# A change to a kernel

A Trainium2 kernel in raw Bass. Each change is traced through the code before it is run; then its result is given, and at the end why.

## The inputs

The reference program's inputs, by name, type and shape:

~~~text
x: float32 [32, 128, 128]
ctx_1024: float32 [32, 128, 128]
g_xattn: float32 [1]
g_ffn: float32 [1]
L0_xattn_Wq: float32 [128, 128]
L0_xattn_bq: float32 [128]
L0_xattn_Wk: float32 [128, 128]
L0_xattn_bk: float32 [128]
L0_xattn_Wv: float32 [128, 128]
L0_xattn_bv: float32 [128]
L0_xattn_Wc: float32 [128, 128]
L0_xattn_bc: float32 [128]
L0_ffn_W_fc: float32 [512, 128]
L0_ffn_W_proj: float32 [128, 512]
~~~

## The kernel

This version passes the check below.

~~~python
from contextlib import ExitStack
import concourse.bass as bass
from concourse import mybir
ALU = mybir.AluOpType
ACT = mybir.ActivationFunctionType
AX_X = mybir.AxisListType.X
F32 = mybir.dt.float32
BF16 = mybir.dt.bfloat16
B = 32
T = 128
D = 128
H = 16
ND = D // H
FF = 4 * D
EPS = 1e-5
SCALE = float(ND) ** -0.5
MASKED = -1e30
BETA = 0.9
THRESHOLD = 1.0
STEPS = 5
PG = 4
NPG = B // PG
G = 2
NG = B // G
HALF = T // 2
PAIRS = H // 2
U = 3
LOWS = PAIRS // 2
TILES = 4
BANKS = 4
PARTS = 3
TURN = PARTS * ND
ROWS = 96
STACK_INC = 16 * 2 * PARTS
SPIKE_OPS = 1 + 2 * (STEPS - 1)
VP = 32
assert PARTS * TURN <= ROWS
def gated_block_kernel(nc, x, ctxT, w_qkv, vectors, w_late, out):
    with ExitStack() as ctx:
        def sb(name, shape, dt=F32):
            return ctx.enter_context(nc.sbuf_tensor(name, shape, dt))
        def pb(name):
            return ctx.enter_context(nc.psum_tensor(name, [128, 512], F32))
        def sem(name):
            return ctx.enter_context(nc.semaphore(name))
        qkv_sb = sb("qkv_sb", [D, 3 * D + 2])
        wk, wq, wv = (qkv_sb[:, i * D:(i + 1) * D] for i in range(3))
        bk_col, bq_col = (qkv_sb[:, 3 * D + i:3 * D + i + 1] for i in range(2))
        late_sb = sb("late_sb", [128, D + FF + FF])
        wc, wfc = late_sb[:, 0:D], late_sb[:, D:D + FF]
        wproj = late_sb[:, D + FF:].rearrange("p (c d) -> p c d", d=D)
        vectors_sb = sb("vectors_sb", [128, 2 * D + 2])
        bv_row, bc_row, gates = vectors_sb[:, 0:D], vectors_sb[:, D:2 * D], vectors_sb[:, 2 * D:]
        bq_scaled = sb("bq_scaled", [D, 1])
        tanh_gates = sb("tanh_gates", [128, 2])
        spike_gain = sb("spike_gain", [128, 1])
        ident = sb("ident", [128, 128])
        ident_bf = sb("ident_bf", [128, 128], BF16)
        low_mask = sb("low_mask", [T, LOWS * T], BF16)
        high_mask = sb("high_mask", [T, PAIRS * HALF], BF16)
        head_here = sb("head_here", [T, 2, 2])
        minus_half = sb("minus_half", [128, PG])
        eps = sb("eps", [128, PG])
        zero_col = sb("zero_col", [128, 1])
        idle = sb("idle", [128, 1])
        x_all = sb("x_all", [T, B, D])
        v_all = sb("v_all", [T, B, D])
        ctx_t = sb("ctx_t", [D, 2, PG * T])
        stats1 = sb("stats1", [T, PG, 6])
        moments1 = sb("moments1", [T, 2, PG, 2])
        var_eps1 = sb("var_eps1", [T, PG])
        rstd1 = sb("rstd1", [T, 2, PG])
        xn1 = sb("xn1", [T, PG, D])
        xn1_t = sb("xn1_t", [D, PG * T])
        q_parts = sb("q_parts", [D, PARTS, B * T], BF16)
        k_parts = sb("k_parts", [D, PARTS, B * T], BF16)
        q_full = sb("q_full", [D, 2, PG * T])
        k_full = sb("k_full", [D, 2, PG * T])
        q_rest = sb("q_rest", [D, PG * T])
        k_rest = sb("k_rest", [D, PG * T])
        q_stack = [sb(f"q_stack{i}", [ROWS, H, G * T], BF16) for i in range(2)]
        k_stack = [sb(f"k_stack{i}", [ROWS, H, G * T], BF16) for i in range(2)]
        probs = [sb(f"probs{i}", [T, PAIRS * (T + HALF)]) for i in range(2)]
        neg_max = sb("neg_max", [T, 2, H])
        row_sum = sb("row_sum", [T, 2, H])
        inv_row = sb("inv_row", [T, H])
        inv_sum = sb("inv_sum", [T, 2, PAIRS, 2])
        v_pad = [sb(f"v_pad{i}", [T, 2 * PAIRS * VP + VP // 2]) for i in range(2)]
        attn_t = sb("attn_t", [D, T])
        stats2 = sb("stats2", [T, 6])
        moments2 = sb("moments2", [T, 2])
        var_eps2 = sb("var_eps2", [T, 1])
        rstd2 = sb("rstd2", [T, 1])
        centred = sb("centred", [T, D])
        xn2 = sb("xn2", [T, 2, D])
        xn2_t = sb("xn2_t", [D, G * T])
        relu = sb("relu", [128, 2, 2 * G * T])
        hidden = sb("hidden", [128, 2, 2 * G * T])
        y_t = sb("y_t", [D, G * T])
        mem = [y_t] + [sb(f"mem{t}", [D, G * T]) for t in range(1, STEPS)]
        charge = sb("charge", [D, G * T])
        spikes = [sb(f"spikes{i}", [D, STEPS, G * T], BF16) for i in range(2)]
        q_dram = nc.dram_tensor("q_dram", [PARTS, D, B * T], BF16).ap()
        k_dram = nc.dram_tensor("k_dram", [2 * PARTS - 1, D, B * T], BF16).ap()
        bank = [pb(f"bank{i}") for i in range(8)]
        k_ps, q_ps, v_ps, t_ps = bank[0:2], bank[2:4], bank[4:6], bank[6:8]
        s_ps = bank[0:BANKS]
        o_ps = bank[4][:, 0:T]
        y_ps = bank[4][:, 128:128 + D]
        tr_ps = bank[5]
        f_ps = bank[6:8]
        count_ps = tr_ps[:, G * T:G * T + G * D]
        qkv_loaded = sem("qkv_loaded")
        vectors_loaded = sem("vectors_loaded")
        late_loaded = sem("late_loaded")
        x_loaded = [sem(f"x_loaded{i}") for i in range(3)]
        ctx_loaded = [sem(f"ctx_loaded{i}") for i in range(2)]
        column_zeroed = sem("column_zeroed")
        k_stacks_zeroed = sem("k_stacks_zeroed")
        q_stack0_zeroed = sem("q_stack0_zeroed")
        q_stack1_zeroed = sem("q_stack1_zeroed")
        v_pad_zeroed = sem("v_pad_zeroed")
        ident_ready = sem("ident_ready")
        masks_ready = sem("masks_ready")
        filled = sem("filled")
        gates_ready = sem("gates_ready")
        gates_scaled = sem("gates_scaled")
        bq_ready = sem("bq_ready")
        stats1_done = sem("stats1_done")
        moments1_ready = sem("moments1_ready")
        var_eps1_ready = sem("var_eps1_ready")
        rstd1_ready = sem("rstd1_ready")
        xn1_ready = sem("xn1_ready")
        xn1_turned = sem("xn1_turned")
        xn1_t_ready = sem("xn1_t_ready")
        k_projected = sem("k_projected")
        q_projected = sem("q_projected")
        v_projected = sem("v_projected")
        k_full_ready = sem("k_full_ready")
        q_full_ready = sem("q_full_ready")
        v_ready = sem("v_ready")
        q_rest_ready = sem("q_rest_ready")
        q_mid_ready = sem("q_mid_ready")
        q_split = sem("q_split")
        k_rest_ready = sem("k_rest_ready")
        k_mid_ready = sem("k_mid_ready")
        k_split = sem("k_split")
        parts_stored = [sem(f"parts_stored{i}") for i in range(2)]
        stack_loaded = [sem(f"stack_loaded{i}") for i in range(2)]
        scores_ready = sem("scores_ready")
        max_ready = sem("max_ready")
        exp_done = sem("exp_done")
        inv_row_ready = sem("inv_row_ready")
        inv_ready = sem("inv_ready")
        v_pad_ready = sem("v_pad_ready")
        pv_done = sem("pv_done")
        attn_t_ready = sem("attn_t_ready")
        y_ready = sem("y_ready")
        bias_added = sem("bias_added")
        x2_ready = sem("x2_ready")
        stats2_done = sem("stats2_done")
        moments2_ready = sem("moments2_ready")
        var_eps2_ready = sem("var_eps2_ready")
        rstd2_ready = sem("rstd2_ready")
        centred_ready = sem("centred_ready")
        xn2_ready = sem("xn2_ready")
        xn2_turned = sem("xn2_turned")
        xn2_t_ready = sem("xn2_t_ready")
        fc_done = sem("fc_done")
        relu_ready = [sem(f"relu_ready{i}") for i in range(2)]
        late_relu_ready = sem("late_relu_ready")
        hidden_ready = sem("hidden_ready")
        late_hidden_ready = sem("late_hidden_ready")
        proj_done = sem("proj_done")
        spike_op_done = sem("spike_op_done")
        spikes_ready = sem("spikes_ready")
        counted = sem("counted")
        result_ready = sem("result_ready")
        stored = sem("stored")
        x_tok = x.rearrange("b t d -> t b d")
        out_tok = out.rearrange("b t d -> t b d")
        STORE_INC = 16 * 3
        def stage1(eng, body):
            body(0, 0)
            with eng.Fori(0, (NPG - 4) // 2) as t:
                body(t * 2 + 1, 1)
                body(t * 2 + 2, 2)
            for g in range(NPG - 3, NPG):
                body(g, g)
        def stage2(eng, body):
            first, tail, last = 8, B - 4, B + 7
            for s in range(first):
                body(s, s)
            with eng.Fori(0, (tail - first) // 4) as t:
                for i in range(4):
                    body(t * 4 + (first + i), first + i)
            for s in range(tail, last):
                body(s, s)
        def loads_of(g, p):
            return 16 * (g // 2 + 1) if isinstance(g, int) else (g - p) * 8 + 16
        def part(t, g, i):
            return t[:, i, bass.ds(g * (PG * T), PG * T)]
        def live(s0):
            odd = s0 % 2 == 1
            return dict(
                scores=s0 < B,
                next_scores=s0 + 1 < B,
                attend=1 <= s0 <= B,
                turn=2 <= s0 <= B + 1,
                fc=not odd and 4 <= s0 <= B + 2,
                proj=odd and 5 <= s0 <= B + 3,
                spikes_a=not odd and 6 <= s0 <= B + 4,
                spikes_b=odd and 7 <= s0 <= B + 5,
                finish=9 <= s0 <= B + 1 if odd else B + 2 <= s0 <= B + 6,
            )
        def group_of(s, s0, lag):
            if isinstance(s, int):
                return (s - lag) // 2
            return ((s - s0) // 2) + (s0 - lag) // 2
        def fc_ps(s0):
            return s_ps[0:2] if s0 >= B + 2 else f_ps
        def scores_of(u, b0):
            return s_ps[(b0 * U + u) % BANKS]
        def score_block(t, u, i):
            return t[:, i * T:(i + 1) * T] if u < 2 else t[:, i * HALF:(i + 1) * HALF]
        def blocks_of(u):
            return LOWS if u < 2 else PAIRS
        def prob(t, high, pair):
            start = PAIRS * T + pair * HALF if high else pair * T
            return t[:, start:start + (HALF if high else T)]
        def v_of(b):
            return v_all[:, b, :] if isinstance(b, int) else v_all[:, bass.ds(b, 1), :].squeeze(1)
        def seq(b):
            return x_all[:, b, :] if isinstance(b, int) else x_all[:, bass.ds(b, 1), :].squeeze(1)
        def settle(dve):
            dve.memset(idle[:], 0.0)
        block = ctx.enter_context(nc.Block())
        @block.sync
        def _(sp):
            def load_ctx(g):
                sp.dma_start(ctx_t[:, g, :], ctxT[:, g * PG * T:(g + 1) * PG * T]).then_inc(ctx_loaded[g], 16)
            def load_x(first, n, loaded):
                b = slice(first * PG, (first + n) * PG)
                sp.dma_start(x_all[:, b, :], x_tok[:, b, :]).then_inc(loaded, 16)
            def keep_parts(g, g0):
                kept = parts_stored[min(g0, 1)]
                tok = bass.ds(g * (PG * T), PG * T)
                sp.wait_ge(q_split, g + 1)
                sp.wait_ge(k_split, g + 1)
                for first, n in ((0, PARTS), (PARTS, PARTS - 1)):
                    sp.dma_start(k_dram[first:first + n, :, tok].rearrange("s r t -> r s t"),
                                 k_parts[:, 0:n, tok]).then_inc(kept, 16)
                sp.dma_start(q_dram[:, :, tok].rearrange("s r t -> r s t"), q_parts[:, :, tok]).then_inc(kept, 16)
            def stack(g, g0):
                p = g0 % 2
                if g0 >= 2:
                    sp.wait_ge(scores_ready, g * (G * U) - G * U)
                for r in range(PARTS):
                    rows = slice(r * TURN, (r + 1) * TURN)
                    for dst, dram, first in ((k_stack, k_dram, r), (q_stack, q_dram, 0)):
                        src = dram[first:first + PARTS, :, bass.ds(g * (G * T), G * T)]\
                            .rearrange("s (d h) t -> (s d) h t", h=H)
                        sp.dma_start(dst[p][rows, :, :], src).then_inc(stack_loaded[p], 16)
            load_x(0, 1, x_loaded[0])
            load_ctx(0)
            load_x(1, 1, x_loaded[1])
            load_ctx(1)
            load_x(2, NPG - 2, x_loaded[2])
            sp.dma_start(late_sb[:], w_late).then_inc(late_loaded, 16)
            keep_parts(0, 0)
            with sp.Fori(0, (NPG - 4) // 2) as t:
                for i in range(2):
                    keep_parts(t * 2 + (1 + i), 1 + i)
            sp.wait_ge(parts_stored[0], STORE_INC)
            sp.wait_ge(k_stacks_zeroed, 2)
            sp.wait_ge(q_stack0_zeroed, 1)
            stack(0, 0)
            keep_parts(NPG - 3, NPG - 3)
            sp.wait_ge(q_stack1_zeroed, 1)
            stack(1, 1)
            for g in range(NPG - 2, NPG):
                keep_parts(g, g)
            sp.wait_ge(parts_stored[1], STORE_INC * (NPG - 1))
            LAG = 5
            def store(f):
                sp.dma_start(out_tok[:, bass.ds(f * G, G), :], x_all[:, bass.ds(f * G, G), :]).then_inc(stored, 16)
            for g in range(2, LAG + 1):
                stack(g, g)
            sp.wait_ge(result_ready, 1)
            store(0)
            with sp.Fori(0, (NG - LAG - 1) // 2) as t:
                for i in range(2):
                    stack(t * 2 + (LAG + 1 + i), LAG + 1 + i)
                    sp.wait_ge(result_ready, t * 2 + (i + 2))
                    store(t * 2 + (i + 1))
            for f in range(NG - LAG, NG):
                sp.wait_ge(result_ready, f + 1)
                store(f)
            sp.wait_ge(stored, 16 * NG)
        @block.scalar
        def _(act):
            act.dma_start(qkv_sb[:], w_qkv).then_inc(qkv_loaded, 16)
            act.dma_start(vectors_sb[:], vectors.partition_broadcast(128)).then_inc(vectors_loaded, 16)
            def zero_k_stack(i):
                rows = k_stack[i][64:ROWS, :, :].rearrange("r h t -> r (h t)").bitcast(F32)
                act.activation(rows, zero_col[64:ROWS, :].to_broadcast([ROWS - 64, H * G * T // 2]), ACT.Copy)\
                    .then_inc(k_stacks_zeroed, 1)
            act.wait_ge(column_zeroed, 1)
            zero_k_stack(0)
            act.wait_ge(qkv_loaded, 16)
            act.wait_ge(vectors_loaded, 16)
            act.activation(tanh_gates[:], gates, ACT.Tanh).then_inc(gates_ready, 1)
            act.mul(bq_scaled[:], bq_col, SCALE).then_inc(bq_ready, 1)
            act.wait_ge(bq_ready, 1)
            def turn_evac(g):
                act.wait_ge(xn1_turned, g + 1)
                act.activation(xn1_t[:], t_ps[0][:], ACT.Copy).then_inc(xn1_t_ready, 1)
            def q_mid(g):
                act.wait_ge(q_rest_ready, g + 1)
                act.activation(part(q_parts, g, 1), q_rest[:], ACT.Copy).then_inc(q_mid_ready, 1)
            def body(g, g0):
                p = g0 % 2
                act.wait_ge(k_projected, g + 1)
                if g0 >= 1:
                    act.wait_ge(k_split, g - 1)
                act.activation(k_full[:, p, :], k_ps[p][:], ACT.Identity, bias=bk_col)
                act.activation(part(k_parts, g, 0), k_ps[p][:], ACT.Identity, bias=bk_col).then_inc(k_full_ready, 1)
                if g0 == 0:
                    turn_evac(0)
                    zero_k_stack(1)
                act.wait_ge(q_projected, g + 1)
                if g0 >= 1:
                    act.wait_ge(q_split, g - 1)
                act.activation(q_full[:, p, :], q_ps[p][:], ACT.Identity, bias=bq_scaled[:], scale=SCALE)
                act.activation(part(q_parts, g, 0), q_ps[p][:], ACT.Identity, bias=bq_scaled[:], scale=SCALE).then_inc(q_full_ready, 1)
                act.wait_ge(k_rest_ready, g + 1)
                act.activation(part(k_parts, g, 1), k_rest[:], ACT.Copy).then_inc(k_mid_ready, 1)
                if g0 < NPG - 1:
                    turn_evac(g + 1)
                if g0 < NPG - 1:
                    q_mid(g)
                if g0 < NPG - 2:
                    act.wait_ge(v_projected, g + 1)
                    act.dma_start(ctx_t[:, p, :], ctxT[:, bass.ds(g * (PG * T) + 2 * PG * T, PG * T)])\
                        .then_inc(ctx_loaded[p], 16)
            stage1(act, body)
            def slot(s, s0):
                on = live(s0)
                p = s0 % 2
                def exps(u):
                    act.wait_ge(max_ready, s * U + (u + 1))
                    for i in range(blocks_of(u)):
                        c = u * LOWS + i
                        e = act.activation(prob(probs[p], u == 2, c % PAIRS), score_block(scores_of(u, s0), u, i), ACT.Exp,
                                           bias=neg_max[:, p, c:c + 1], accum_out=row_sum[:, p, c:c + 1])
                    e.then_inc(exp_done, 1)
                def relus(half):
                    f = group_of(s, s0, 4 + p)
                    act.wait_ge(fc_done, f * 2 + (half + 1))
                    if s0 >= B + 2:
                        act.wait_ge(late_hidden_ready, s0 - B - 1)
                    elif s0 >= 7:
                        act.wait_ge(hidden_ready, f * 2 + (half - 1))
                    act.activation(relu[:, half, :], fc_ps(s0)[half][:], ACT.Relu)\
                        .then_inc(late_relu_ready if s0 >= B else relu_ready[0], 1)
                    if s0 >= B:
                        act.wait_ge(late_relu_ready, s0 - B + 1)
                        act.wait_ge(proj_done, f)
                        act.activation(hidden[:, half, :], relu[:, half, :], ACT.Square).then_inc(late_hidden_ready, 1)
                def turn_evac(lag):
                    f = group_of(s, s0, lag)
                    act.wait_ge(xn2_turned, f * G + G)
                    if s0 - lag >= G:
                        act.wait_ge(fc_done, f * 2)
                    act.activation(xn2_t[:], tr_ps[:, 0:G * T], ACT.Copy).then_inc(xn2_t_ready, 1)
                if on["scores"]:
                    if s0 >= 2:
                        act.wait_ge(pv_done, s - 1)
                        act.wait_ge(inv_row_ready, s - 1)
                    exps(0)
                    if s0 == 0:
                        q_mid(NPG - 1)
                if on["proj"]:
                    if s0 < B:
                        relus(0)
                    else:
                        relus(1)
                if on["scores"]:
                    exps(1)
                if on["fc"] and s0 <= B:
                    turn_evac(4)
                if on["scores"]:
                    exps(2)
                if on["fc"] and s0 >= B:
                    relus(0)
                if s0 == B + 1:
                    turn_evac(3)
            stage2(act, slot)
        @block.gpsimd
        def _(pool):
            pool.memset(zero_col[:], 0.0).then_inc(column_zeroed, 1)
            pool.memset(ident[:], 0.0)
            pool.memset(ident_bf[:], 0.0)
            pool.memset(minus_half[:], -0.5)
            pool.memset(eps[:], EPS)
            pool.memset(low_mask[:], 0.0)
            pool.memset(high_mask[:], 0.0).then_inc(filled, 1)
            pool.wait_ge(filled, 1)
            for t in (ident, ident_bf):
                last = pool.affine_select(out=t[:], in_=t[:], compare_op=ALU.not_equal, fill=1.0, base=0,
                                          pattern=[[-1, 128]], channel_multiplier=1)
            last.then_inc(ident_ready, 1)
            for t in v_pad:
                last = pool.memset(t[:], 0.0)
            last.then_inc(v_pad_zeroed, 1)
            def rstd1_of(g, g0):
                if g0 >= 1:
                    pool.wait_ge(rstd1_ready, g)
                if g0 >= 2:
                    pool.wait_ge(xn1_ready, g - 1)
                pool.wait_ge(moments1_ready, g + 1)
                pool.tensor_tensor(var_eps1[:], moments1[:, g0 % 2, :, 1], eps[:], ALU.add).then_inc(var_eps1_ready, 1)
                pool.wait_ge(var_eps1_ready, g + 1)
                pool.tensor_tensor(rstd1[:, g0 % 2, :], var_eps1[:], minus_half[:], ALU.pow).then_inc(rstd1_ready, 1)
            rstd1_of(0, 0)
            for first_step in (True, False):
                rows, base = (T, HALF) if first_step else (HALF, 0)
                for t, w in ((low_mask, T), (high_mask, HALF)):
                    m = t[0:rows, :].rearrange("p (j q) -> p j q", q=w)
                    f = pool.affine_select(out=m, in_=m, compare_op=ALU.is_ge, fill=MASKED, base=base,
                                           pattern=[[0, m.shape[1]], [1, w]], channel_multiplier=-1)
                if first_step:
                    f.then_inc(filled, 1)
                    pool.wait_ge(filled, 2)
                else:
                    f.then_inc(masks_ready, 1)
            rstd1_of(1, 1)
            def body(g, g0):
                p = g0 % 2
                if 0 < g0 < NPG - 2:
                    rstd1_of(g + 2, g0 + 2)
                pool.wait_ge(k_full_ready, g + 1)
                if g0 >= 1:
                    pool.wait_ge(k_split, g)
                pool.tensor_tensor(k_rest[:], k_full[:, p, :], part(k_parts, g, 0), ALU.subtract).then_inc(k_rest_ready, 1)
                if g0 == 0:
                    pool.memset(q_stack[0][:].rearrange("r h t -> r (h t)").bitcast(F32), 0.0).then_inc(q_stack0_zeroed, 1)
                    rstd1_of(2, 2)
                pool.wait_ge(k_mid_ready, g + 1)
                pool.tensor_tensor(part(k_parts, g, 2), k_rest[:], part(k_parts, g, 1), ALU.subtract).then_inc(k_split, 1)
            stage1(pool, body)
            def slot(s, s0):
                on = live(s0)
                p = s0 % 2
                if on["attend"]:
                    pool.wait_ge(inv_row_ready, s)
                    if s0 >= 2:
                        pool.wait_ge(v_pad_ready, s - 1)
                    pool.tensor_tensor(inv_sum[:], inv_row[:].rearrange("p (l r) -> p l r", l=2).unsqueeze(3)
                                       .to_broadcast([T, 2, PAIRS, 2]),
                                       head_here[:].unsqueeze(2).to_broadcast([T, 2, PAIRS, 2]), ALU.mult).then_inc(inv_ready, 1)
                    pool.wait_ge(inv_ready, s)
                    if s0 >= 3:
                        pool.wait_ge(pv_done, s - 2)
                    for high in range(2):
                        dst = v_pad[1 - p][:, high * PAIRS * VP:(high + 1) * PAIRS * VP]\
                            .rearrange("p (r c) -> p r c", c=VP)[:, :, VP // 2:].rearrange("p r (a d) -> p r a d", a=2)
                        vp = pool.tensor_tensor(dst, v_of(s - 1).rearrange("p (r a d) -> p r a d", a=2, d=ND),
                                                inv_sum[:, high, :, :].unsqueeze(3).to_broadcast([T, PAIRS, 2, ND]), ALU.mult)
                    vp.then_inc(v_pad_ready, 1)
                def square(half):
                    f = group_of(s, s0, 5)
                    pool.wait_ge(relu_ready[half], f + 1)
                    if s0 >= 7 and half == 0:
                        pool.wait_ge(proj_done, f)
                    pool.tensor_tensor(hidden[:, half, :], relu[:, half, :], relu[:, half, :], ALU.mult)\
                        .then_inc(hidden_ready, 1)
                if on["proj"] and s0 <= B:
                    square(0)
                if on["proj"] and s0 <= B:
                    square(1)
                if on["turn"]:
                    if s0 >= 3:
                        pool.wait_ge(xn2_ready, s - 2)
                    pool.wait_ge(moments2_ready, s - 1)
                    pool.tensor_tensor(var_eps2[:], moments2[:, 1:2], eps[:, 0:1], ALU.add).then_inc(var_eps2_ready, 1)
                    pool.wait_ge(var_eps2_ready, s - 1)
                    pool.tensor_tensor(rstd2[:], var_eps2[:], minus_half[:, 0:1], ALU.pow).then_inc(rstd2_ready, 1)
                    pool.tensor_tensor(centred[:], seq(s - 2), moments2[:, 0:1].to_broadcast([T, D]), ALU.subtract)\
                        .then_inc(centred_ready, 1)
                    pool.wait_ge(centred_ready, s - 1)
                    if s0 >= 4:
                        pool.wait_ge(xn2_turned, s - 3)
                    pool.wait_ge(rstd2_ready, s - 1)
                    pool.tensor_tensor(xn2[:, p, :], centred[:], rstd2[:].to_broadcast([T, D]), ALU.mult).then_inc(xn2_ready, 1)
                if on["scores"]:
                    if s0 == 0:
                        pool.wait_ge(gates_scaled, 2)
                        pool.wait_ge(xn1_ready, NPG)
                    pool.tensor_tensor(seq(s), seq(s), bc_row, ALU.add).then_inc(bias_added, 1)
            stage2(pool, slot)
        @block.tensor
        def _(pe):
            pe.wait_ge(qkv_loaded, 16)
            def turn(g):
                pe.wait_ge(xn1_ready, g + 1)
                for i in range(PG):
                    t = pe.transpose(t_ps[0][:, i * T:(i + 1) * T], xn1[:, i, :], ident[:])
                t.then_inc(xn1_turned, 1)
            def body(g, g0):
                p = g0 % 2
                pe.wait_ge(ctx_loaded[p], loads_of(g, p))
                if g0 >= 1:
                    pe.wait_ge(k_full_ready, g - 1)
                pe.matmul(k_ps[p][:], wk, ctx_t[:, p, :], start=True, stop=True).then_inc(k_projected, 1)
                if g0 == 0:
                    pe.wait_ge(ident_ready, 1)
                    turn(0)
                pe.wait_ge(xn1_t_ready, g + 1)
                if g0 >= 1:
                    pe.wait_ge(q_full_ready, g - 1)
                pe.matmul(q_ps[p][:], wq, xn1_t[:], start=True, stop=True).then_inc(q_projected, 1)
                if g0 == 0:
                    turn(1)
                if g0 >= 1:
                    pe.wait_ge(v_ready, g - 1)
                for i in range(PG):
                    for half in range(2):
                        for head, rows in ((0, half), (1, 1 - half)):
                            dst = v_ps[p][rows * HALF:(rows + 1) * HALF, i * D:(i + 1) * D]
                            m = pe.matmul(dst.rearrange("p (r a d) -> p r a d", a=2, d=ND)[:, :, head, :],
                                          ctx_t[:, p, i * T + half * HALF:i * T + (half + 1) * HALF],
                                          wv.rearrange("k (r a d) -> k r a d", a=2, d=ND)[:, :, head, :],
                                          start=True, stop=True)
                m.then_inc(v_projected, 1)
                if 0 < g0 < NPG - 1:
                    turn(g + 1)
            stage1(pe, body)
            def scores(u, b, b0):
                buf, i = (b0 // G) % 2, b0 % G
                at = i * T
                if u == 0 and i == 0:
                    pe.wait_ge(stack_loaded[buf], ((b - b0) // 4 + (b0 // 4 + 1)) * STACK_INC)
                if b0 * U + u >= BANKS:
                    pe.wait_ge(exp_done, b * U + (u + 1 - BANKS))
                ps = scores_of(u, b0)
                pe.matmul(ps[:], ident_bf[:], (low_mask if u < 2 else high_mask)[:], start=True, stop=False)
                for i in range(blocks_of(u)):
                    pair = (u * LOWS + i) % PAIRS
                    keys = (0, HALF) if u < 2 else (HALF, T)
                    for rows in range(2):
                        h = pair * 2 + (rows if u < 2 else 1 - rows)
                        m = pe.matmul(score_block(ps, u, i)[rows * HALF:(rows + 1) * HALF, :],
                                      k_stack[buf][:, h, at + keys[0]:at + keys[1]],
                                      q_stack[buf][:, h, at + keys[0]:at + T],
                                      start=False, stop=(i == blocks_of(u) - 1))
                m.then_inc(scores_ready, 1)
            pe.wait_ge(masks_ready, 1)
            pe.wait_ge(k_stacks_zeroed, 2)
            pe.wait_ge(q_stack0_zeroed, 1)
            pe.wait_ge(q_stack1_zeroed, 1)
            pe.wait_ge(k_full_ready, NPG)
            scores(0, 0, 0)
            scores(1, 0, 0)
            pe.wait_ge(q_full_ready, NPG)
            pe.wait_ge(v_ready, NPG)
            scores(2, 0, 0)
            scores(0, 1, 1)
            pe.wait_ge(late_loaded, 16)
            def slot(s, s0):
                on = live(s0)
                p = s0 % 2
                def attend(high):
                    if not high:
                        pe.wait_ge(v_pad_ready, s)
                        if s0 >= 2:
                            pe.wait_ge(x2_ready, s - 1)
                    for place in range(2):
                        for tile in range(TILES):
                            pair = place * TILES + tile
                            at = (high * PAIRS + pair) * VP + (0 if place else VP // 2)
                            m = pe.matmul(o_ps[32 * tile:32 * tile + 32, high * HALF:], v_pad[1 - p][:, at:at + 32],
                                          prob(probs[1 - p], high, pair), start=(not high and place == 0),
                                          stop=(high == 1 and place == 1))
                    if high:
                        m.then_inc(pv_done, 1)
                def fc(c):
                    f = group_of(s, s0, 4)
                    if c == 0:
                        pe.wait_ge(xn2_t_ready, f + 1)
                        if s0 == B + 2:
                            pe.wait_ge(exp_done, B * U)
                        elif s0 >= 6:
                            pe.wait_ge(spike_op_done, f * SPIKE_OPS + (1 - SPIKE_OPS))
                    if c == 2 and 6 <= s0 <= B:
                        pe.wait_ge(relu_ready[1], f)
                    m = pe.matmul(fc_ps(s0)[c // 2][:, (c % 2) * G * T:(c % 2 + 1) * G * T],
                                  wfc[:, c * 128:(c + 1) * 128], xn2_t[:], start=True, stop=True)
                    if c % 2 == 1:
                        m.then_inc(fc_done, 1)
                def proj(c):
                    f = group_of(s, s0, 5)
                    if s0 == B + 3:
                        if c == 0:
                            pe.wait_ge(spike_op_done, f * SPIKE_OPS + (1 - SPIKE_OPS))
                    if s0 > B:
                        if c % 2 == 0:
                            pe.wait_ge(late_hidden_ready, s0 - B + c // 2)
                    elif c % 2 == 0:
                        pe.wait_ge(hidden_ready, f * 2 + (c // 2 + 1))
                    m = pe.matmul(f_ps[0][:, 0:G * T], wproj[:, c, :], hidden[:, c // 2, (c % 2) * G * T:(c % 2 + 1) * G * T],
                                  start=(c == 0), stop=(c == FF // 128 - 1))
                    if c == FF // 128 - 1:
                        m.then_inc(proj_done, 1)
                def ffn(first):
                    for c in range(first, first + 2):
                        if on["fc"]:
                            fc(c)
                        if on["proj"]:
                            proj(c)
                def count():
                    f = group_of(s, s0, 9 if p else 8)
                    if s0 <= B + 2:
                        pe.wait_ge(xn2_t_ready, group_of(s, s0, 5 if p else 4) + 1)
                    if s0 >= 11:
                        pe.wait_ge(result_ready, f)
                    buf = spikes[(s0 - (9 if p else 8)) // 2 % 2]
                    for t in range(STEPS):
                        if t in (0, STEPS - 1):
                            pe.wait_ge(spikes_ready, f * STEPS + (t + 1 if t else STEPS - 1))
                        for i in range(G):
                            m = pe.matmul(count_ps[:, i * D:(i + 1) * D], buf[:, t, i * T:(i + 1) * T], ident_bf[:],
                                          start=(t == 0 and i == 0), stop=(t == STEPS - 1 and i == G - 1))
                    m.then_inc(counted, 1)
                def turn_x2():
                    pe.wait_ge(xn2_ready, s - 1)
                    if p == 0 and s0 >= 4:
                        pe.wait_ge(xn2_t_ready, group_of(s, s0, 2))
                    if p == 1 and s0 >= 9:
                        pe.wait_ge(result_ready, group_of(s, s0, 9) + 1)
                    pe.transpose(tr_ps[:, p * T:(p + 1) * T], xn2[:, p, :], ident[:]).then_inc(xn2_turned, 1)
                if s0 < B + 2 and on["finish"]:
                    count()
                if s0 >= B:
                    ffn(0)
                if on["attend"]:
                    attend(0)
                if on["attend"]:
                    attend(1)
                if on["next_scores"]:
                    scores(1, s + 1, s0 + 1)
                if s0 < B:
                    ffn(0)
                if on["attend"]:
                    pe.wait_ge(attn_t_ready, s)
                    pe.matmul(y_ps, attn_t[:], wc, start=True, stop=True).then_inc(y_ready, 1)
                if on["next_scores"]:
                    scores(2, s + 1, s0 + 1)
                if on["turn"] and (s0 < B - 1 or s0 == B):
                    turn_x2()
                if s0 + 2 < B:
                    scores(0, s + 2, s0 + 2)
                ffn(2)
                if s0 in (B - 1, B + 1):
                    turn_x2()
                if s0 >= B + 2 and on["finish"]:
                    count()
            stage2(pe, slot)
        @block.vector
        def _(dve):
            def moments_of(g, g0):
                if g0 >= 1:
                    dve.wait_ge(moments1_ready, g)
                dve.wait_ge(x_loaded[min(g0, 2)], 16)
                settle(dve)
                for i in range(PG):
                    st = dve.bn_stats(stats1[:, i, :], x_all[:, bass.ds(g * PG + i, 1), :].squeeze(1)
                                      if not isinstance(g, int) else x_all[:, g * PG + i, :])
                st.then_inc(stats1_done, 1)
                if g0 >= 2:
                    dve.wait_ge(rstd1_ready, g - 1)
                dve.wait_ge(stats1_done, g + 1)
                settle(dve)
                for i in range(PG):
                    ag = dve.bn_aggr(moments1[:, g0 % 2, i, :], stats1[:, i, :])
                ag.then_inc(moments1_ready, 1)
            def normalise(g, g0):
                dve.wait_ge(moments1_ready, g + 1)
                dve.wait_ge(rstd1_ready, g + 1)
                if g0 >= 1:
                    dve.wait_ge(xn1_turned, g)
                for i in range(PG):
                    xs = x_all[:, g * PG + i, :] if isinstance(g, int) else x_all[:, bass.ds(g * PG + i, 1), :].squeeze(1)
                    n = dve.tensor_scalar(xn1[:, i, :], xs, moments1[:, g0 % 2, i, 0:1],
                                          rstd1[:, g0 % 2, i:i + 1], ALU.subtract, ALU.mult)
                n.then_inc(xn1_ready, 1)
            dve.memset(q_stack[1][64:ROWS, :, :].rearrange("r h t -> r (h t)").bitcast(F32), 0.0).then_inc(q_stack1_zeroed, 1)
            for rows in range(2):
                here = head_here[rows * HALF:(rows + 1) * HALF, :, :].rearrange("p l a -> p (l a)")
                dve.memset(here[:, 0:4:3], 1.0 - rows)
                dve.memset(here[:, 1:3], float(rows))
            moments_of(0, 0)
            normalise(0, 0)
            moments_of(1, 1)
            dve.wait_ge(vectors_loaded, 16)
            dve.wait_ge(gates_ready, 1)
            dve.tensor_scalar(spike_gain[:], tanh_gates[:, 1:2], 1.0 / STEPS, None, ALU.mult).then_inc(gates_scaled, 1)
            dve.tensor_scalar(bc_row, bc_row, tanh_gates[:, 0:1], None, ALU.mult).then_inc(gates_scaled, 1)
            def maxes(u, b, b0):
                dve.wait_ge(scores_ready, b * U + (u + 1))
                if u == 0 and b0 >= 2:
                    dve.wait_ge(exp_done, b * U - U)
                n = blocks_of(u)
                dve.tensor_reduce(neg_max[:, b0 % 2, u * LOWS:u * LOWS + n],
                                  scores_of(u, b0)[:].rearrange("p (j q) -> p j q", j=n), AX_X, ALU.max, negate=True).then_inc(max_ready, 1)
            def q_last(g):
                dve.wait_ge(q_mid_ready, g + 1)
                dve.tensor_tensor(part(q_parts, g, 2), q_rest[:], part(q_parts, g, 1), ALU.subtract).then_inc(q_split, 1)
            bv_b = bv_row.unsqueeze(1).to_broadcast([T, PG, D])
            def body(g, g0):
                p = g0 % 2
                if g0 < NPG - 1:
                    normalise(g + 1, g0 + 1)
                if g0 == 0:
                    moments_of(2, 2)
                elif g0 < NPG - 3:
                    moments_of(g + 3, g0 + 3)
                if g0 == NPG - 1:
                    maxes(0, 0, 0)
                dve.wait_ge(q_full_ready, g + 1)
                if g0 >= 1:
                    dve.wait_ge(q_split, g)
                dve.tensor_tensor(q_rest[:], q_full[:, p, :], part(q_parts, g, 0), ALU.subtract).then_inc(q_rest_ready, 1)
                if g0 == 0:
                    moments_of(3, 3)
                dve.wait_ge(v_projected, g + 1)
                dve.tensor_tensor(v_all[:, bass.ds(g * PG, PG), :], v_ps[p][:].rearrange("p (b d) -> p b d", b=PG), bv_b,
                                  ALU.add).then_inc(v_ready, 1)
                if g0 == NPG - 1:
                    maxes(1, 0, 0)
                if g0 < NPG - 1:
                    q_last(g)
            stage1(dve, body)
            dve.wait_ge(v_ready, NPG)
            dve.wait_ge(v_pad_zeroed, 1)
            dve.wait_ge(gates_scaled, 2)
            def slot(s, s0):
                on = live(s0)
                p = s0 % 2
                spiking = on["spikes_a"] or on["spikes_b"]
                ffn_group = group_of(s, s0, 6 + p) if spiking else None
                def spikes_of(t):
                    f = ffn_group
                    if t == 0 and s0 >= 10:
                        dve.wait_ge(counted, f - 1)
                    if t == STEPS - 1:
                        dve.wait_ge(spike_op_done, f * SPIKE_OPS + SPIKE_OPS)
                    dve.tensor_scalar(spikes[(s0 - 6 - p) // 2 % 2][:, t, :], mem[t][:], THRESHOLD, None, ALU.is_gt)\
                        .then_inc(spikes_ready, 1)
                def spike_op(n):
                    f = ffn_group
                    if n == 0:
                        dve.wait_ge(proj_done, f + 1)
                        if s0 >= 8:
                            dve.wait_ge(spike_op_done, f * SPIKE_OPS)
                        op = dve.tensor_copy(y_t[:], f_ps[0][:, 0:G * T])
                    else:
                        before, after = mem[(n - 1) // 2], mem[(n + 1) // 2]
                        dve.wait_ge(spike_op_done, f * SPIKE_OPS + n)
                        if n % 2:
                            op = dve.scalar_tensor_tensor(out=charge[:], in0=before[:], scalar=BETA, in1=y_t[:],
                                                          op0=ALU.mult, op1=ALU.add)
                        else:
                            op = dve.scalar_tensor_tensor(out=mem[n // 2][:], in0=before[:], scalar=THRESHOLD,
                                                          in1=charge[:], op0=ALU.is_gt, op1=ALU.subtract, reverse1=True)
                    op.then_inc(spike_op_done, 1)
                    if n % 2:
                        spikes_of(n // 2)
                def evacuate_attn():
                    dve.wait_ge(pv_done, s)
                    if s0 >= 2:
                        dve.wait_ge(y_ready, s - 1)
                    dve.tensor_copy(attn_t[:], o_ps).then_inc(attn_t_ready, 1)
                def x2_of(b):
                    dve.wait_ge(y_ready, b + 1)
                    dve.wait_ge(bias_added, b + 1)
                    dve.scalar_tensor_tensor(out=seq(b), in0=y_ps, scalar=tanh_gates[:, 0:1], in1=seq(b),
                                             op0=ALU.mult, op1=ALU.add).then_inc(x2_ready, 1)
                def result():
                    f = group_of(s, s0, 9 if p else 8)
                    dve.wait_ge(counted, f + 1)
                    xs = x_all[:, bass.ds(f * G, G), :]
                    dve.scalar_tensor_tensor(out=xs, in0=count_ps.rearrange("p (b d) -> p b d", b=G), scalar=spike_gain[:],
                                             in1=xs, op0=ALU.mult, op1=ALU.add).then_inc(result_ready, 1)
                first_op = 1 if on["spikes_a"] else 5
                if on["attend"]:
                    dve.wait_ge(exp_done, s * U)
                    if s0 >= 2:
                        dve.wait_ge(inv_ready, s - 1)
                    dve.reciprocal(inv_row[:], row_sum[:, 1 - p, :]).then_inc(inv_row_ready, 1)
                if s0 == B + 1:
                    spike_op(first_op)
                if on["turn"]:
                    x2_of(s - 2)
                if on["scores"]:
                    maxes(2, s, s0)
                if on["next_scores"]:
                    maxes(0, s + 1, s0 + 1)
                if on["turn"]:
                    if s0 >= 3:
                        dve.wait_ge(moments2_ready, s - 2)
                    dve.wait_ge(x2_ready, s - 1)
                    settle(dve)
                    dve.bn_stats(stats2[:], seq(s - 2)).then_inc(stats2_done, 1)
                if on["proj"] and s0 < B:
                    f = group_of(s, s0, 5)
                    dve.wait_ge(fc_done, f * 2 + 2)
                    if s0 >= 7:
                        dve.wait_ge(hidden_ready, f * 2)
                    dve.tensor_scalar(relu[:, 1, :], f_ps[1][:], 0.0, None, ALU.max).then_inc(relu_ready[1], 1)
                if on["spikes_a"]:
                    spike_op(0)
                if on["turn"]:
                    if s0 >= 3:
                        dve.wait_ge(centred_ready, s - 2)
                        dve.wait_ge(rstd2_ready, s - 2)
                    dve.wait_ge(stats2_done, s - 1)
                    settle(dve)
                    dve.bn_aggr(moments2[:], stats2[:]).then_inc(moments2_ready, 1)
                if spiking and s0 != B + 1:
                    spike_op(first_op)
                if on["finish"] and s0 < B:
                    result()
                if spiking:
                    spike_op(first_op + 1)
                if s0 == 0:
                    q_last(NPG - 1)
                if on["attend"] and s0 < B:
                    evacuate_attn()
                if on["next_scores"]:
                    maxes(1, s + 1, s0 + 1)
                if spiking:
                    spike_op(first_op + 2)
                if spiking:
                    spike_op(first_op + 3)
                if on["spikes_b"]:
                    spikes_of(STEPS - 1)
                if s0 == B:
                    evacuate_attn()
                if on["finish"] and s0 > B:
                    result()
            stage2(dve, slot)
_OUT = ((B, T, D), "float32")
def kernel(x, ctx_1024, g_xattn, g_ffn, L0_xattn_Wq, L0_xattn_bq, L0_xattn_Wk, L0_xattn_bk, L0_xattn_Wv,
           L0_xattn_bv, L0_xattn_Wc, L0_xattn_bc, L0_ffn_W_fc, L0_ffn_W_proj):
    import numpy as np
    import concourse.bacc as bacc
    from concourse.bass_utils import run_bass_kernel_spmd
    def t(a):
        return np.ascontiguousarray(np.asarray(a).T)
    def by_dim(a):
        return np.ascontiguousarray(np.asarray(a).reshape(H, ND, -1).transpose(1, 0, 2).reshape(D, -1))
    wc_rows = t(L0_xattn_Wc).reshape(2, TILES, 2 * ND, D).transpose(1, 0, 2, 3).reshape(D, D)
    w_proj = t(L0_ffn_W_proj).reshape(FF // 128, 128, D).transpose(1, 0, 2).reshape(128, FF)
    laid_out = dict(
        x=np.ascontiguousarray(x),
        ctxT=np.ascontiguousarray(np.asarray(ctx_1024).reshape(B * T, D).T),
        w_qkv=np.concatenate([t(by_dim(L0_xattn_Wk)), t(by_dim(L0_xattn_Wq)), t(L0_xattn_Wv),
                              by_dim(L0_xattn_bk), by_dim(L0_xattn_bq)], axis=1),
        vectors=np.concatenate([np.asarray(a) for a in (L0_xattn_bv, L0_xattn_bc, g_xattn, g_ffn)]),
        w_late=np.concatenate([wc_rows, t(L0_ffn_W_fc), w_proj], axis=1),
    )
    nc = bacc.Bacc("TRN2", target_bir_lowering=False, num_devices=1)
    arrays, args = {}, []
    for name, a in laid_out.items():
        arrays[f"in_{name}"] = a
        args.append(nc.dram_tensor(f"in_{name}", a.shape, mybir.dt.from_np(a.dtype), kind="ExternalInput").ap())
    args.append(nc.dram_tensor("out_0", _OUT[0], mybir.dt.from_np(np.dtype(_OUT[1])), kind="ExternalOutput").ap())
    gated_block_kernel(nc, *args)
    r = run_bass_kernel_spmd(nc, [arrays], core_ids=[0])
    return r.results[0]["out_0"]
~~~

## The check

Each version is built for the chip and then run in the instruction-level simulator with its race detector on. The run must end, and the outputs must be finite and agree with the reference within bounds. A version can fail by a data race, a semaphore race, a deadlock, NaN or inf, wrong values, a read of memory that it has not written, or a refusal by the build. The simulator fills memory that was never written with NaN and refuses most reads of bytes that still belong to an earlier tile.

## Change 1, to the kernel above

~~~diff
--- before.py
+++ after.py
@@ -613,7 +613,7 @@
                     if c == FF // 128 - 1:
                         m.then_inc(proj_done, 1)
                 def ffn(first):
-                    for c in range(first, first + 2):
+                    for c in (first, first + 1):
                         if on["fc"]:
                             fc(c)
                         if on["proj"]:
@@ -639,7 +639,7 @@
                     if p == 1 and s0 >= 9:
                         pe.wait_ge(result_ready, group_of(s, s0, 9) + 1)
                     pe.transpose(tr_ps[:, p * T:(p + 1) * T], xn2[:, p, :], ident[:]).then_inc(xn2_turned, 1)
-                if s0 < B + 2 and on["finish"]:
+                if s0 < B and on["finish"]:
                     count()
                 if s0 >= B:
                     ffn(0)
@@ -651,6 +651,8 @@
                     scores(1, s + 1, s0 + 1)
                 if s0 < B:
                     ffn(0)
+                if s0 == B:
+                    ffn(2)
                 if on["attend"]:
                     pe.wait_ge(attn_t_ready, s)
                     pe.matmul(y_ps, attn_t[:], wc, start=True, stop=True).then_inc(y_ready, 1)
@@ -660,10 +662,11 @@
                     turn_x2()
                 if s0 + 2 < B:
                     scores(0, s + 2, s0 + 2)
-                ffn(2)
+                if s0 != B:
+                    ffn(2)
                 if s0 in (B - 1, B + 1):
                     turn_x2()
-                if s0 >= B + 2 and on["finish"]:
+                if s0 > B and on["finish"]:
                     count()
             stage2(pe, slot)
         @block.vector
@@ -786,8 +789,7 @@
                     dve.wait_ge(bias_added, b + 1)
                     dve.scalar_tensor_tensor(out=seq(b), in0=y_ps, scalar=tanh_gates[:, 0:1], in1=seq(b),
                                              op0=ALU.mult, op1=ALU.add).then_inc(x2_ready, 1)
-                def result():
-                    f = group_of(s, s0, 9 if p else 8)
+                def result(f):
                     dve.wait_ge(counted, f + 1)
                     xs = x_all[:, bass.ds(f * G, G), :]
                     dve.scalar_tensor_tensor(out=xs, in0=count_ps.rearrange("p (b d) -> p b d", b=G), scalar=spike_gain[:],
@@ -830,7 +832,7 @@
                 if spiking and s0 != B + 1:
                     spike_op(first_op)
                 if on["finish"] and s0 < B:
-                    result()
+                    result(group_of(s, s0, 9))
                 if spiking:
                     spike_op(first_op + 1)
                 if s0 == 0:
@@ -839,6 +841,8 @@
                     evacuate_attn()
                 if on["next_scores"]:
                     maxes(1, s + 1, s0 + 1)
+                if s0 == B + 4:
+                    result(NG - 2)
                 if spiking:
                     spike_op(first_op + 2)
                 if spiking:
@@ -847,8 +851,8 @@
                     spikes_of(STEPS - 1)
                 if s0 == B:
                     evacuate_attn()
-                if on["finish"] and s0 > B:
-                    result()
+                if s0 in (B + 1, B + 3, B + 6):
+                    result({B + 1: NG - 4, B + 3: NG - 3, B + 6: NG - 1}[s0])
             stage2(dve, slot)
 _OUT = ((B, T, D), "float32")
 def kernel(x, ctx_1024, g_xattn, g_ffn, L0_xattn_Wq, L0_xattn_bq, L0_xattn_Wk, L0_xattn_bk, L0_xattn_Wv,
~~~

### Trace

1. The diff, in order.
 - `ffn`: `range(first, first + 2)` becomes the tuple `(first, first + 1)`; the c values stay the same.
 - PE `count()` at the head of a slot: condition `s0 < B + 2` becomes `s0 < B`. It touches `count_ps` (bank 5, columns 256 to 511), `counted`, `result_ready`, `spikes_ready`, `xn2_t_ready`.
 - PE `ffn(2)` in slot B (32) moves ahead of the `attn_t_ready` wait and the y matmul. It touches banks 6/7, `relu_ready[1]`, `fc_done`.
 - PE `count()` at the end of a slot: `s0 >= B + 2` becomes `s0 > B`.
 - DVE `result` takes f as a parameter; the call for s0 < B passes `group_of(s, s0, 9)`.
 - DVE `result(NG - 2)` goes into slot 36 between two spike ops; the late calls are now at slots 33, 35 and 38.

2. The `ffn` tuple. For first = 0 it gives c = 0, 1 and for first = 2 it gives c = 2, 3, as the range did. No effect.

3. Which slots call `count()`. `finish` is true for odd s0 from 9 to 33 and for even s0 from 34 to 38, so 34, 36, 38. Before the change, slots 9 to 33 counted at the head with f = (s0 - 9)/2 = 0 to 12, and 34, 36, 38 at the end with f = 13, 14, 15. After it, 9 to 31 count at the head (f = 0 to 11), and 33, 34, 36, 38 at the end (f = 12 to 15). Each f is counted once, so the total of `counted` stays 16. Only slot 33 moves: its count of f = 12 now follows everything else in that slot.

4. DVE results. Slots 9 to 31 give f = 0 to 11. `{B + 1: NG - 4, B + 3: NG - 3, B + 6: NG - 1}` gives 33→12, 35→13, 38→15, and slot 36 gives 14. All 16 occur once, in order, and the final `result_ready` is 16, which the store loop needs. The parameter form is legal: f is an int in the tail, and the traced value is computed as before in the loop.

5. `ffn(2)` in slot 32. fc is on (f = 14), proj is off because s0 is even. Does fc(2) ask for something that now comes later on PE? `if c == 2 and 6 <= s0 <= B: pe.wait_ge(relu_ready[1], f)` asks for 14; DVE slot 31 does the relu of group 13, bringing it to 14. That relu waits `fc_done` ≥ 28, from PE slot 30. fc(0) was already ahead of the y matmul and asks `spike_op_done` ≥ 14*9 - 8 = 118, which is `spike_op(0)` of group 13 in DVE slot 32, placed before `evacuate_attn` there. It needs `proj_done` ≥ 14 from PE slot 31. No cycle, and bank 7 is freed by `relu_ready[1]`. Closed.

6. Slot 33 on PE, run in the new order. s = s0 = 33, p = 1, an int slot since tail = 28.
 - Head count: `s0 < B` is false, skipped. `counted` stands at 12.
 - `ffn(0)`: proj of f = 14, c = 0, waits `late_hidden_ready` ≥ 33 - 32 + 0 = 1, supplied by ACT `relus(0)` in slot 32.
 - `attend` is off (limit B), `next_scores` off, no y matmul.
 - `if on["turn"] and (s0 < B - 1 or s0 == B)` is false for 33.
 - `ffn(2)`: proj c = 2 waits `late_hidden_ready` ≥ 2, supplied by ACT `relus(1)` in slot 33, which comes before that engine's `turn_evac(3)`. Passes.
 - `if s0 in (B - 1, B + 1): turn_x2()` runs.
 - Then `if s0 > B and on["finish"]: count()`.

7. What does `turn_x2` in slot 33 wait for? `pe.wait_ge(xn2_ready, s - 1)` is 32, supplied by Pool in slot 33. Then:
`if p == 1 and s0 >= 9: pe.wait_ge(result_ready, group_of(s, s0, 9) + 1)`.
`group_of` with an int is (33 - 9)//2 = 12, so the wait is `result_ready` ≥ 13. The results up to DVE slot 31 are f = 0 to 11, which make 12. The thirteenth is `result(NG - 4)`, f = 12, at the end of DVE slot 33.

8. Can that result come without PE passing the wait? `result` begins `dve.wait_ge(counted, f + 1)`, that is `counted` ≥ 13. The only increment of `counted` is `m.then_inc(counted, 1)` in `count()`. Twelve counts have been issued through slot 31; the thirteenth is the one PE issues after `turn_x2` in slot 33. PE issues its stream in program order, so it stands at the `result_ready` wait and never reaches the count. DVE stands at `counted` ≥ 13. A two-engine cycle, with no other producer of either semaphore. Before the change the count stood at the head of slot 33, ahead of this wait, and fed it.

9. Does an odd slot in the earlier range have the same shape? Slot 31: the count of f = 11 is at the head, DVE `result` of f = 11 comes mid-slot, and `turn_x2` waits `result_ready` ≥ 12. The order is good. Only slot 33 is broken.

10. Bank 5 for the same count. Would it be a conflict if PE could go on? Its guard is `group_of(s, s0, 5) + 1` = 15, while ACT's `turn_evac(3)` reading `tr_ps` after the last transpose yields `xn2_t_ready` 16. Count matmuls into columns 256 onward would be unordered with that read of bank 5; the Trainium skill's PSUM page says a PE write and a ScalarE read of one bank × quadrant collide whatever the columns. But the last transpose is never issued, so ACT waits for `xn2_turned` ≥ 32 at 31 and this read never occurs. A second fault, masked.

11. Slots 34 to 38. Count f = 13 waits `result_ready` ≥ 13, and count f = 14 in slot 36 waits ≥ 14, from DVE slot 35. `result(14)` in DVE slot 36 waits `counted` ≥ 15, from PE slot 36, which waits `spikes_ready` 75, all issued by DVE slot 35. In slot 36 `spikes_of(0)` asks `counted` ≥ 14, from PE slot 34. These moves are consistent by themselves, but are never reached.

12. Weighing. The cycle in slot 33 depends on no timing: `turn_x2` needs result 12, result 12 needs count 12, and count 12 is behind `turn_x2` on PE. The bank 5 hazard lies behind it. Nothing in steps 2 to 5 yields an earlier failure. The run is forecast to stop with PE, DVE and ACT waiting, and SP waiting on the remaining results.

Verdict before the run: it deadlocks (chance of passing: 2 in 100).

### Result

The version deadlocked.

~~~text
DeadlockException: Deadlock detected!
simulate(): machine quiescent with 8 timeline(s) still parked — deadlock:
  Core 0: PE waits for DVE, DVE waits for PE.
  The program has branches, so an instruction said to be still to come may never run.
  Core 0: PE is stuck at I-2872 (Matmult, kernel.py:641): result_ready (Sem171) is 12 and must be >= 13. DVE I-4043 (TensorScalarPtr, kernel.py:795) would add 1, but DVE is stuck at it; 3 more instructions would add to it.
  Core 0: DVE is stuck at I-4043 (TensorScalarPtr, kernel.py:795): counted (Sem170) is 12 and must be >= 13. PE I-2886 (Matmult, kernel.py:632) would add 1, but comes 11 instructions after I-2872, where PE is stuck; 3 more instructions would add to it.
  Core 0: ACT is stuck at I-892 (EventSemaphore, just before kernel.py:375): xn2_turned (Sem159) is 31 and must be >= 32. PE I-2872 (Matmult, kernel.py:641) would add 1, but PE is stuck at it.
  Core 0: SP is stuck at I-270 (DMACopy, kernel.py:286): result_ready (Sem171) is 12 and must be >= 13. DVE I-4043 (TensorScalarPtr, kernel.py:795) would add 1, but DVE is stuck at it; 3 more instructions would add to it.
  Core 0: PL is stuck at I-4116 (EventSemaphore, just after kernel.py:495): barrier_Pool_Activation_PE_DVE_SP_gather (Sem96) is 0 and must be >= 4. ACT I-4107 (Drain, just after kernel.py:369) would add 1, but comes 11 instructions after I-892, where ACT is stuck; 3 more instructions would add to it.
~~~

## Trying a fix

Steps 7 and 8 found it: I-2872 is slot 33's `turn_x2`, holding PE at `result_ready` 12 of 13; I-4043 is `result(NG - 4)`, holding DVE at `counted` 12 of 13. I-2886, the missing count, follows on PE, so it must precede the transpose.

~~~diff
--- before.py
+++ after.py
@@ -665,8 +665,8 @@
                 if s0 != B:
                     ffn(2)
+                if s0 > B and on["finish"]:
+                    count()
                 if s0 in (B - 1, B + 1):
                     turn_x2()
-                if s0 > B and on["finish"]:
-                    count()
             stage2(pe, slot)
         @block.vector
~~~

Count 12 stays behind `ffn(2)` but now feeds `result(NG - 4)`, so `turn_x2` can pass. ACT's last read of bank 5 follows that transpose, hence follows the count too, which closes the hazard of step 10. The later `ffn(2)` waits in slot 33 rest on ACT alone. Slots 34, 36 and 38 call no `turn_x2`, and their counts find results 13, 14 and 15. A remaining risk is an unseen race in the moved results. Chance of passing: 94 in 100.

The patched version passed the check.

The run confirms that this order clears the deadlock and shows no new race in the moved results; the patched version was not run on a chip. The swap cures the fault. It gives up only count 12's place behind `turn_x2()`. The head of slot 33 is another place for it. "rest on ACT alone" is too narrow: `relus(1)` itself waits on `fc_done`, `hidden_ready` and `proj_done`, which PE and Pool raise by slot 32.

## Why change 1 failed

An engine takes its stream in order, so a wait may not stand ahead of work on the same engine that must feed it through another engine. Before the change the head position of the count protected slot 33.

The deciding rule, a queue executed in order with waits that block it, comes from the code and the message. The Trainium skill's page on debugging hangs names unsatisfiable semaphore waits as a cause of hangs, so a chip would hang too (not run).

The trace in hindsight. The verdict of a deadlock was right, and steps 7 and 8 decided it. A detail of step 1 is off: `ffn(2)` in slot 32 writes bank 7 alone (proj is off there, and c = 2 and 3 go to `f_ps[1]`), not banks 6/7. The result also bears out step 10's remark that ACT waits at `xn2_turned` 31 for 32. The second fault named there, count matmuls in bank 5 unordered with the ACT read of `tr_ps`, was masked and never run by itself. The patched version does not have it: its count of f = 12 comes before `turn_x2()`, which waits for the result of that count, so the ACT read that follows the transpose is ordered after it.

To carry over. When a producer's work is moved later in its engine's stream, list every wait that the same engine now meets first, and check whether any of them depends, directly or through other engines, on the increment that was moved.
